# A change to a kernel

A Trainium2 kernel in raw Bass. Each change is traced through the code before it is run; then its result is given, and at the end why.

## The inputs

From the reference program:

~~~python
kernel_name = 'mk_adj_preln_d2_adj_r2_b048bf'
_drawn_inputs = setup_inputs
def setup_inputs(seed: int=0):
    np.random.seed(seed)
    _w = jnp.asarray
    def _rec_inputs():
        import jax
        import jax.numpy as jnp
        _gk = jax.random.key(seed)
        x = -0.0002928 + 1 * jax.random.normal(jax.random.fold_in(_gk, 1), (2048, 256), jnp.float32)
        _a = jax.random.bernoulli(jax.random.fold_in(_gk, 2), 0.000976562, (2048, 2048))
        _a = jnp.logical_or(_a, jnp.swapaxes(_a, -1, -2))
        _a = jnp.logical_or(_a, jnp.eye(2048, dtype=bool))
        _af = _a.astype(jnp.float32)
        _af = _af * jax.random.uniform(jax.random.fold_in(_gk, 3), (2048, 2048), jnp.float32, 0.05, 0.00012207)
        adj = _af
        return (x, adj)
    x, adj = _rec_inputs()
    def _L0_gnn_setup():
        import jax, jax.numpy as jnp
        import numpy as np
        N = 4096
        INPUT_DIM = 256
        HIDDEN_DIM = 128
        def gcn_layer(adj, x, w):
            return jax.nn.relu(adj @ (x @ w))
        key = jax.random.key(seed)
        ks = jax.random.split(key, 8)
        scale = 0.05
        X = jax.random.normal(ks[0], (N, INPUT_DIM), dtype=jnp.float32)
        adj_ = jax.random.uniform(ks[1], (N, N), dtype=jnp.float32) / N
        dims = [(INPUT_DIM, HIDDEN_DIM), (HIDDEN_DIM, HIDDEN_DIM), (HIDDEN_DIM, HIDDEN_DIM // 2), (HIDDEN_DIM // 2, HIDDEN_DIM), (HIDDEN_DIM, HIDDEN_DIM), (HIDDEN_DIM, INPUT_DIM)]
        Ws = [jax.random.normal(ks[2 + i], d, dtype=jnp.float32) * scale for i, d in enumerate(dims)]
        return {'X': X, 'adj_': adj_, 'W1': Ws[0], 'W2': Ws[1], 'W3': Ws[2], 'W4': Ws[3], 'W5': Ws[4], 'W6': Ws[5]}
    _L0_gnn_all = _L0_gnn_setup()
    _L0_gnn_in = {k: v for k, v in _L0_gnn_all.items() if k in ('W1', 'W2', 'W3', 'W4', 'W5', 'W6')}
    del _L0_gnn_all
    def _L1_gnn_setup():
        import jax, jax.numpy as jnp
        import numpy as np
        N = 4096
        IN_F = 256
        OUT_F = 256
        key = jax.random.key(seed)
        k1, k2, k3 = jax.random.split(key, 3)
        x = jax.random.normal(k1, (N, IN_F), dtype=jnp.float32)
        adj = jax.random.uniform(k2, (N, N), dtype=jnp.float32)
        W = jax.random.normal(k3, (IN_F, OUT_F), dtype=jnp.float32) * 0.1
        return {'x': x, 'adj': adj, 'W': W}
    _L1_gnn_all = _L1_gnn_setup()
    _L1_gnn_in = {k: v for k, v in _L1_gnn_all.items() if k in ('W',)}
    del _L1_gnn_all
    return {'x': x, 'adj': adj, 'L0_gnn_W1': _L0_gnn_in['W1'], 'L0_gnn_W2': _L0_gnn_in['W2'], 'L0_gnn_W3': _L0_gnn_in['W3'], 'L0_gnn_W4': _L0_gnn_in['W4'], 'L0_gnn_W5': _L0_gnn_in['W5'], 'L0_gnn_W6': _L0_gnn_in['W6'], 'L1_gnn_W': _L1_gnn_in['W']}
def setup_inputs(seed=0):
    import zlib
    import numpy as np
    out = dict(_drawn_inputs(seed))
    spreads = {}
    factors = {'L0_gnn_W1': 8.0,
     'L0_gnn_W2': 8.0,
     'L0_gnn_W3': 8.0,
     'L0_gnn_W4': 8.0,
     'L0_gnn_W5': 8.0,
     'L0_gnn_W6': 8.0}
    for name, (base, spread) in spreads.items():
        noise = np.random.default_rng([zlib.crc32(name.encode()), seed]).standard_normal(out[name].shape)
        drawn = base * np.exp(spread * noise) if base else spread * noise
        out[name] = jnp.asarray(drawn.astype(out[name].dtype))
    for name, factor in factors.items():
        out[name] = (out[name] * factor).astype(out[name].dtype)
    return out
~~~

## The kernel

This version passes the check below. Parts that the changes do not touch are left out, as marked.

~~~python
from contextlib import ExitStack
import concourse.bass as bass
from concourse import mybir
P = 128
F32 = mybir.dt.float32
F16 = mybir.dt.float16
BF16 = mybir.dt.bfloat16
I32 = mybir.dt.int32
ALU = mybir.AluOpType
ACT = mybir.ActivationFunctionType
AX = mybir.AxisListType
RMAX = bass.bass_isa.ReduceOp.max
# ... lines 13 to 22 left out
def adjacency_net(nc, x, adj, adj_t, w1, w2, w3, w4, w5, w6, w7, out):
    N, D = x.shape
    NC = N // P
    H = w1.shape[1]
    Q = w3.shape[1]
    IT = 512
    G = N // IT
    CG = IT // P
# ... lines 31 to 34 left out
    with ExitStack() as ctx:
        def sb(name, shape, dt):
            return ctx.enter_context(nc.sbuf_tensor(name, shape, dt))
        def sem(name):
            return ctx.enter_context(nc.semaphore(name))
# ... lines 40 to 47 left out
        w7s = sb("w7s", [P, 2, D], F32)
        zT = sb("zT", [P, IT], F32)
# ... lines 50 to 83 left out
        dO = sb("dO", [P, NC], F32)
        dI = sb("dI", [P, NC], F32)
        sc7 = sb("sc7", [P, 1], F32)
# ... lines 87 to 108 left out
        h_c = [flat(t, 1, F32).rearrange("p (c f) -> p c f", c=CG) for t in (z_hi, z_lo)]
        z1_h = [flat(t, 0, F32).rearrange("p (c f) -> p c f", c=NC // 2) for t in (z_hi, z_lo)]
        abs_h = [flat(t, 1, BF16) for t in (z_hi, z_lo)]
        hT = at_hi[:, :, N - IT:N].bitcast(F32)
        diag = w7s[:, :, :].bitcast(BF16)
        absw = at_lo[:, NC - 1, 0:3 * P + Q].bitcast(BF16)
        slot3 = ring[:, 3, :].bitcast(F16)
        again = (ring[:, 0, :], ring[:, 2, :])
        w7_halves = slot3[:, 0:4 * D].rearrange("p (s h n) -> p s h n", s=2, h=2)
        w6_halves = slot3[:, 4 * D:6 * D].rearrange("p (s n) -> p s n", s=2)
        x6 = ring[:, 0, 0:CG * D].rearrange("p (c f) -> p c f", c=CG)
        pT = ring[:, 1, 0:IT]
        gsrc = (pT, zT[:, :])
        gT = slot3[:, 6 * D:6 * D + 4 * IT].rearrange("p (h s n) -> p h s n", h=2, s=2)
        tH = gT[:, 0]
        mH = gT[:, 1]
        w45_halves = slot3[:, 6 * D + 4 * IT:6 * D + 4 * IT + 4 * P].rearrange("p (w s n) -> p w s n", w=2, s=2)
        tmp = ring[:, 1, IT:IT + CG * D].rearrange("p (c f) -> p c f", c=CG)
        y32 = flat(z_hi, 1, F32).rearrange("p (c f) -> p c f", c=CG)
        yI = ring[:, 0, CG * D:CG * D + 2 * IT].rearrange("p (h n) -> p h n", h=2)
        y1 = ring[:, 2, :].bitcast(F16).rearrange("p (s c f) -> p s c f", s=2, c=NC)
        def abs_of(c):
            if c in (NC - 4, NC - 3):
                return abs_h[c % 2]
            return at_lo[:, c + CG if c < NC - CG else 2 * NC - 3 - c, :].bitcast(BF16)
        def z1_of(c):
            return z1_h[c // (NC // 2)][:, c % (NC // 2), :]
        acc = ctx.enter_context(nc.psum_tensor("acc", [P, G * IT], F32))
        work = ctx.enter_context(nc.psum_tensor("work", [P, G, IT], F32))
# ... lines 138 to 143 stand in the diff
        left_in = sem("left_in")
        w_first = sem("w_first")
        w_in = sem("w_in")
        w_late = sem("w_late")
        consts = sem("consts")
        eyes = sem("eyes")
        absw_done = sem("absw_done")
        norm_mm = sem("norm_mm")
        norm_read = sem("norm_read")
        dve_step = sem("dve_step")
        pool_step = sem("pool_step")
        ln_var = sem("ln_var")
        ln_pow = sem("ln_pow")
        ln_ready = sem("ln_ready")
        xm_done = sem("xm_done")
        hT_mm = sem("hT_mm")
        hT_done = sem("hT_done")
        z1_mm = sem("z1_mm")
        z1_ready = sem("z1_ready")
        l1_mm = sem("l1_mm")
        r_mm = sem("r_mm")
        red_done = sem("red_done")
        redm_done = sem("redm_done")
        diag_ready = sem("diag_ready")
        tab_mm = sem("tab_mm")
        tab_ready = sem("tab_ready")
        z_mm = sem("z_mm")
        z_act = sem("z_act")
        z_split = sem("z_split")
# ... lines 173 to 177 left out
        t_ready = sem("t_ready")
# ... lines 179 to 193 left out
        g_hi = sem("g_hi")
        g_split = sem("g_split")
# ... lines 196 to 199 left out
        yI_copied = sem("yI_copied")
        gw_mm = sem("gw_mm")
        o_relu = sem("o_relu")
        o_done = sem("o_done")
# ... lines 204 to 208 left out
        def _(sp):
            def load_x(p):
                a, b = (0, pieces[1][1]) if p == 0 else pieces[p + 1]
                sp.dma_start(xs[:, a:b, :], x_v[:, a:b, :]).then_inc(x_in[p], 16)
            def load_columns(c):
                sp.dma_start(ring[:, c % CG, :], adj_t[c * P:(c + 1) * P, :]).then_inc(row_in[c % CG], 16)
            load_x(0)
            sp.dma_start(W1, w1.rearrange("(h p) n -> p h n", p=P)).then_inc(w_first, 16)
            sp.dma_start(ring[:, 0, 0:N // 2], adj_t[0:P, 0:N // 2]).then_inc(left_in, 16)
            sp.dma_start(ring[:, 0, N // 2:N], adj_t[0:P, N // 2:N]).then_inc(row_in[0], 16)
            load_x(1)
            load_columns(1)
            load_x(2)
            load_columns(2)
            for dst, src in ((W2, w2), (W3, w3), (W5, w5), (W4[0:Q, :], w4), (W4[Q:P, :], w4)):
                sp.dma_start(dst, src).then_inc(w_in, 16)
            load_columns(3)
            load_x(3)
            load_x(4)
            sp.dma_start(w6s[:, :], w6).then_inc(w_late, 16)
            for c in range(CG, NC):
                sp.wait_ge(l1_mm, c - CG + 1)
                sp.wait_ge(a_lo, c - CG + 1)
                load_columns(c)
            sp.wait_ge(tab_mm, G)
            sp.dma_start(w7s[:, :, :], w7.rearrange("(h p) n -> p h n", p=P)).then_inc(w_late, 16)
            sp.wait_ge(acc_done, G)
            sp.wait_ge(a_lo, NC)
            for b in range(NC):
# ... lines 238 to 244 stand in the diff
            sp.wait_ge(stored, 16 * (len(stores) - 1))
        @block.gpsimd
        def _(pool):
            nc.gpsimd.memset(half[:, :], -0.5).then_inc(consts, 1)
            nc.gpsimd.memset(ones[:, :], 1.0).then_inc(consts, 1)
            nc.gpsimd.memset(eye[:, :], 0.0).then_inc(pool_step, 1)
            pool.wait_ge(pool_step, 1)
            nc.gpsimd.affine_select(out=eye[:, :], in_=eye[:, :], compare_op=ALU.not_equal, fill=1.0, base=0,
                                    pattern=[[-1, P]], channel_multiplier=1).then_inc(consts, 1)
            nc.gpsimd.memset(mirror[:, :], MIRROR).then_inc(consts, 1)
            pool.wait_ge(consts, 4)
            pool_steps = [1]
            def pool_then(ins):
                pool_steps[0] += 1
                ins.then_inc(pool_step, 1)
                pool.wait_ge(pool_step, pool_steps[0])
            def deviations(p):
                a, b = pieces[p]
                pool.wait_ge(ln_var, p + 1)
                nc.gpsimd.tensor_tensor(rstd[:, a:b], var[:, a:b], half[:, a:b], ALU.pow).then_inc(ln_pow, 1)
            def column_scale(c):
                c = slice(c, c + 1)
                pool.wait_ge(abs_done, c.stop)
                nc.gpsimd.tensor_scalar(colz[:, c], rowsum[:, c], TINY, TO_HALF, ALU.max, ALU.mult)
                pool_then(nc.gpsimd.tensor_scalar(colk[:, c], rowsum[:, c], TINY, TO_HALF * ONE_BIT, ALU.max, ALU.mult))
                pool_then(nc.gpsimd.tensor_tensor(colz[:, c], colk[:, c], colz[:, c], ALU.subtract))
                pool_then(nc.gpsimd.tensor_tensor(ainv[:, c], colk[:, c], colz[:, c], ALU.subtract))
                nc.gpsimd.tensor_tensor(ascale[:, c].bitcast(I32), mirror[:, :], ainv[:, c].bitcast(I32),
                                        ALU.subtract).then_inc(a_scale, 1)
# ... lines 274 to 296 left out
            with pool.Fori(0, G) as g:
                pool.wait_ge(ln_var, g + (len(pieces) + 1))
                nc.gpsimd.tensor_tensor(rstd[:, bass.ds(g * CG, CG)], var[:, bass.ds(g * CG, CG)],
                                        half[:, 0:CG], ALU.pow).then_inc(ln_pow, 1)
        @block.scalar
        def _(act):
            def hT_copy(p):
                a, b = pieces[p]
                act.wait_ge(hT_mm, p + 1)
                nc.scalar.activation(hT[:, a:b, :], work01[:, 0:(b - a) * D].rearrange("p (c f) -> p c f", c=b - a),
                                     ACT.Copy).then_inc(hT_done, 1)
# ... lines 308 to 315 left out
            def high_halves(c):
                act.wait_ge(a_scale, c + 1)
                act.wait_ge(z1_mm, [k for k, (a, b) in enumerate(pieces) if a <= c < b][0] + 1)
                nc.scalar.activation(at_hi[:, c, :], ring[:, c % CG, :], ACT.Copy,
                                     scale=ascale[:, c:c + 1]).then_inc(a_hi, 1)
            def tab_copy(g):
                act.wait_ge(tab_mm, g + 1)
                nc.scalar.activation(tabrow[:, g * IT:(g + 1) * IT], work[:, TAB_BANK[g], :],
                                     ACT.Copy).then_inc(tab_ready, 1)
# ... lines 325 to 344 left out
            def z_bank(l, it, width):
                b = work[:, 0, :] if l == 5 else acc[:, bass.ds(it * IT, CG * width)]
                return b.rearrange("p (c f) -> p c f", c=CG)
            def hi(l, it, width, relu=False):
# ... lines 349 to 352 left out
                else:
                    nc.scalar.activation(z_hi[:, l % 2, bass.ds(it * CG, CG), 0:width],
                                         z_bank(l, it, width), ACT.Copy,
                                         scale=mm[:, l + 1:l + 2]).then_inc(z_act, 1)
            def row_degrees(b):
                act.wait_ge(again_in[b % 2], 16 * (b // 2) + 16)
                nc.scalar.activation(again[b % 2], again[b % 2], ACT.Copy,
                                     accum_out=degree[:, b:b + 1]).then_inc(deg_row, 1)
            def t_hi(l, it):
                act.wait_ge(t_ready, it + (4 * (l - 1) + 1))
# ... lines 363 to 368 left out
                src, scale = (zT[:, :], mm[:, 4:5]) if l == 3 else (pT, tmul4[:, 0:1])
                nc.scalar.activation(tH[:, 0, :], src, ACT.Copy, scale=scale).then_inc(t_high, 1)
            def mid_hi(it):
# ... lines 372 to 374 left out
                nc.scalar.activation(mH[:, 0, :], work[:, it, :], ACT.Relu).then_inc(mid_high, 1)
# ... lines 376 to 396 left out
                    row_degrees(CG * 3 + k)
            act.wait_ge(z_scale, 5)
            with act.Fori(0, G) as it:
                hi(5, it, P)
            def g6_high(it):
                act.wait_ge(acc_done, 4 * 5 + it + 1)
                nc.scalar.activation(gT[:, 0, 0, :], acc[:, it * IT:(it + 1) * IT], ACT.Copy,
                                     scale=gmul[:, 0:1]).then_inc(g_hi, 1)
            def normed(dst, k, r, n):
                return nc.scalar.activation(dst, xs[:, k:k + 1, :], ACT.Relu, scale=r[:, k:k + 1], bias=n[:, k:k + 1])
            act.wait_ge(w_split, 2)
            for it in range(G):
                g6_high(it)
                act.wait_ge(z_mm, it + (4 * 5 + 1))
                nc.scalar.activation(x6, work2, ACT.Relu, scale=s6[:, 0:1]).then_inc(x_relu, 1)
                act.wait_ge(ln_ready, it + 1)
                act.wait_ge(z_split, it + 4 * 5)
                for c in range(CG):
                    last = normed(tmp[:, c:c + 1, :], it * CG + c, rstd, nbias)
                last.then_inc(z_act, 1)
            def identity(it):
                if it > 0:
                    act.wait_ge(yt_mm, it)
                for c in range(CG):
                    last = normed(y32[:, c:c + 1, :], it * CG + c, rstd_i, nbias_i)
                last.then_inc(yI_done, 1)
            def identity_copy(it):
                act.wait_ge(yt_mm, it + 1)
# ... lines 425 to 440 stand in the diff
            act.wait_ge(z_split, 4 * 6)
            g_high(0, 0)
# ... lines 443 to 452 stand in the diff
            def step(ins):
                steps[0] += 1
                ins.then_inc(dve_step, 1)
                dve.wait_ge(dve_step, steps[0])
            def loop_step(ins, i, per, n):
                if per == 0:
                    step(ins)
                    return
                ins.then_inc(dve_step, 1)
                dve.wait_ge(dve_step, i * per + (steps[0] + n))
            def scale_of(l, bound, signal, count):
                step(nc.vector.tensor_scalar(bnd[:, l:l + 1], bound, TINY, TO_HALF, ALU.max, ALU.mult))
                step(nc.vector.tensor_scalar(zinv[:, l:l + 1].bitcast(I32), bnd[:, l:l + 1].bitcast(I32), EXPONENT,
                                             None, ALU.bitwise_and))
                nc.vector.reciprocal(zmul[:, l:l + 1], zinv[:, l:l + 1]).then_inc(signal, 1)
                dve.wait_ge(signal, count)
            dve.wait_ge(consts, 3)
            nc.vector.tensor_copy(eyeb[:, :], eye[:, :]).then_inc(eyes, 1)
            nc.vector.tensor_copy(onesb[:, :], ones[:, :]).then_inc(eyes, 1)
            nc.vector.tensor_tensor(eye2[:, :], eye[:, 0:Q], eye[:, Q:P], ALU.add).then_inc(eyes, 1)
            def ln_stats(p):
                a, b = pieces[p]
                dve.wait_ge(x_in[max(p - 1, 0)], 16)
                for c in range(a, b):
                    last = nc.vector.bn_stats(stat[:, c - a, :], xs[:, c, :])
                step(last)
                for c in range(a, b):
                    last = nc.vector.bn_aggr(mv[:, c, :], stat[:, c - a, :])
                step(last)
                nc.vector.tensor_scalar(var[:, a:b], mv[:, a:b, 1], EPS, None, ALU.add).then_inc(ln_var, 1)
            def centred(p):
# ... lines 484 to 486 left out
                for c in range(a, b):
                    last = nc.vector.tensor_scalar(h_c[c // CG % 2][:, c % CG, :], xs[:, c, :], mv[:, c, 0:1], 0.0,
                                                   ALU.subtract, ALU.max)
                last.then_inc(xm_done, 1)
            def z1_scaled(p):
# ... lines 492 to 494 left out
                for c in range(a, b):
                    last = nc.vector.tensor_scalar(z1_of(c), work[:, 3, (c - a) * P:(c - a + 1) * P], rstd[:, c:c + 1],
                                                   None, ALU.mult)
                last.then_inc(z1_ready, 1)
            def column_scale(c):
                c = slice(c, c + 1)
# ... lines 501 to 511 left out
            def low_halves(c):
# ... lines 513 to 515 left out
                nc.vector.scalar_tensor_tensor(out=at_lo[:, c, :], in0=ring[:, c % CG, :], scalar=ascale[:, c:c + 1],
                                               in1=at_hi[:, c, :], op0=ALU.mult, op1=ALU.subtract).then_inc(a_lo, 1)
# ... lines 518 to 533 left out
            def evacuate(l, it, relu):
# ... lines 535 to 537 left out
                src, t, d = acc[:, bass.ds(it * IT, IT)], tabrow[:, bass.ds(it * IT, IT)], pT if l == 4 else zT[:, :]
                if relu:
                    ins = nc.vector.scalar_tensor_tensor(out=d, in0=src, scalar=0.0, in1=t, op0=ALU.max, op1=ALU.mult)
                else:
                    ins = nc.vector.tensor_tensor(d, src, t, ALU.mult)
                ins.then_inc(t_ready, 1)
            def lo(l, it, width):
                dve.wait_ge(z_act, it + (4 * l - 3))
                c = bass.ds(it * CG, CG)
# ... lines 547 to 550 left out
                src = work[:, 0, :] if l == 5 else acc[:, bass.ds(it * IT, CG * width)]
                nc.vector.scalar_tensor_tensor(
                    out=dst, in0=src.rearrange("p (c f) -> p c f", c=CG),
                    scalar=mm[:, l + 1:l + 2], in1=z_hi[:, l % 2, c, 0:width], op0=ALU.mult,
                    op1=ALU.subtract).then_inc(z_split, 1)
# ... lines 556 to 585 left out
            def own_maxima():
                nc.vector.tensor_reduce(red[:, 1:2], ainv[:, :], AX.X, ALU.max)
                dve.wait_ge(r_mm, 5)
                nc.vector.tensor_reduce(red[:, 0:1], work[:, 2, :], AX.X, ALU.max).then_inc(red_done, 1)
# ... lines 590 to 601 left out
            def weight_norms():
                dve.wait_ge(norm_mm, 1)
                for l, n, width in ((2, 0, P), (3, P, Q), (5, P + Q, P), (4, 2 * P + Q, P)):
                    last = nc.vector.tensor_reduce(cnorm[:, l:l + 1], work[:, 2, n:n + width], AX.X, ALU.max)
# ... lines 606 to 657 left out
            def split(l, it):
                if l == 3:
                    dve.wait_ge(z_act, it + (4 * l - 3))
                    c = bass.ds(it * CG, CG)
                    step(nc.vector.tensor_copy(z_hi[:, 1, c, 0:Q], tmp[:, :, 0:Q]))
                    nc.vector.tensor_tensor(z_hi[:, 1, c, Q:P], tmp[:, :, 0:Q], z_hi[:, 1, c, 0:Q],
                                            ALU.subtract).then_inc(z_split, 1)
                else:
                    lo(l, it, Q if l == 2 else P)
            def t_lo(l, it):
                dve.wait_ge(t_high, 4 * (l - 3) + it + 1)
                src, scale = (zT[:, :], mm[:, 4:5]) if l == 3 else (pT, tmul4[:, 0:1])
                nc.vector.scalar_tensor_tensor(out=tH[:, 1, :], in0=src, scalar=scale, in1=tH[:, 0, :], op0=ALU.mult,
                                               op1=ALU.subtract).then_inc(t_split, 1)
            def mid_lo(it):
                dve.wait_ge(mid_high, it + 1)
                nc.vector.scalar_tensor_tensor(out=mH[:, 1, :], in0=work[:, it, :], scalar=0.0, in1=mH[:, 0, :],
                                               op0=ALU.max, op1=ALU.subtract).then_inc(mid_split, 1)
            def middle_weights():
# ... lines 677 to 682 left out
                for k, (w, room) in enumerate(((W4, W4_ROOM), (W5, W5_ROOM))):
                    step(nc.vector.tensor_scalar(w, w, wrec[:, k:k + 1], room, ALU.mult, ALU.mult))
                    step(nc.vector.tensor_copy(w45_halves[:, k, 0], w))
                    nc.vector.tensor_tensor(w45_halves[:, k, 1], w, w45_halves[:, k, 0],
                                            ALU.subtract).then_inc(w45_split, 1)
            def degrees():
                dve.wait_ge(deg_row, NC)
                nc.vector.tensor_scalar(t16[:, :], degree[:, :], 1.0, None, ALU.add).then_inc(deg_sum, 1)
            def degree_scale():
# ... lines 692 to 699 left out
                step(nc.vector.tensor_scalar(sc7[:, :], R[:, :], 1.0, gmax[:, 6:7], ALU.add, ALU.mult))
                step(nc.vector.tensor_scalar(sc7[:, :], sc7[:, :], LN_BOUND * TO_HALF, None, ALU.mult))
                step(nc.vector.tensor_scalar(g7inv[:, :].bitcast(I32), sc7[:, :].bitcast(I32), EXPONENT, None,
                                             ALU.bitwise_and))
                step(nc.vector.reciprocal(sc7[:, :], g7inv[:, :]))
                step(nc.vector.tensor_scalar(dI[:, :], dcol[:, :], sc7[:, 0:1], None, ALU.mult))
                step(nc.vector.tensor_tensor(sc7[:, :], sc7[:, :], zinv[:, 7:8], ALU.mult))
                step(nc.vector.tensor_scalar(dO[:, :], dcol[:, :], g7inv[:, 0:1], winv[:, 1:2], ALU.mult, ALU.mult))
            def late_weights():
# ... lines 709 to 720 left out
                for w, mul, halves in ((w6s[:, :], wmul[:, 0:1], w6_halves), (w7s[:, :, :], wmul[:, 1:2], w7_halves)):
                    step(nc.vector.tensor_scalar(w, w, mul, None, ALU.mult))
                    step(nc.vector.tensor_copy(halves[:, 0], w))
                    nc.vector.tensor_tensor(halves[:, 1], w, halves[:, 0], ALU.subtract).then_inc(w_split, 1)
            for l in (2, 3, 4):
                z_maximum(l, Q if l in (3, 4) else P)
                next_scale(l)
                if l == 2:
                    dve.wait_ge(w_late, 32)
                    nc.vector.tensor_reduce(wmax[:, 0:1], w6s[:, :], AX.X, ALU.max, apply_absolute_value=True)
                    nc.vector.tensor_reduce(wmax[:, 1:2], w7s[:, :, :], AX.XY, ALU.max,
                                            apply_absolute_value=True).then_inc(wmax_done, 1)
                    middle_weights()
                if l == 2:
                    with dve.Fori(0, G) as it:
                        evacuate(2, it, relu=True)
                        split(2, it)
                elif l == 3:
                    for it in range(G):
                        evacuate(3, it, relu=False)
                        t_lo(3, it)
                        split(3, it)
                else:
                    for k in range(G + 1):
                        if k < G:
                            evacuate(4, k, relu=False)
                            t_lo(4, k)
                        if k > 0:
                            split(4, k - 1)
                        if k < G:
                            mid_lo(k)
                dve.wait_ge(z_split, 4 * l)
            z_maximum(5, P)
            next_scale(5)
            for it in range(G):
                evacuate(5, it, relu=True)
                split(5, it)
                if it == 0:
                    degrees()
                if it == 1:
# ... lines 761 to 768 stand in the diff
                                               scalar=gmul[:, 0:1], in1=gT[:, 0, 0, :], op0=ALU.mult,
                                               op1=ALU.subtract).then_inc(g_split, 1)
            def x1_stats(it):
                c = slice(it * CG, it * CG + CG)
                dve.wait_ge(x_relu, it + 1)
                nc.vector.tensor_tensor(xs[:, c, :], xs[:, c, :], x6, ALU.add).then_inc(x1_done, 1)
                dve.wait_ge(x1_done, it + 1)
                for k in range(CG):
                    last = nc.vector.bn_stats(stat[:, k, :], xs[:, it * CG + k, :])
                step(last)
                for k in range(CG):
                    last = nc.vector.bn_aggr(mv[:, it * CG + k, :], stat[:, k, :])
                step(last)
                nc.vector.tensor_scalar(var[:, c], mv[:, c, 1], EPS, None, ALU.add).then_inc(ln_var, 1)
                dve.wait_ge(ln_pow, it + (len(pieces) + 1))
                nc.vector.tensor_tensor(rstd_i[:, c], rstd[:, c], dI[:, c], ALU.mult)
                step(nc.vector.tensor_tensor(rstd[:, c], rstd[:, c], dY[:, c], ALU.mult))
                nc.vector.scalar_tensor_tensor(out=nbias_i[:, c], in0=mv[:, c, 0], scalar=-1.0, in1=rstd_i[:, c],
                                               op0=ALU.mult, op1=ALU.mult)
                nc.vector.scalar_tensor_tensor(out=nbias[:, c], in0=mv[:, c, 0], scalar=-1.0, in1=rstd[:, c],
                                               op0=ALU.mult, op1=ALU.mult).then_inc(ln_ready, 1)
            def split_y(it):
                c = slice(it * CG, it * CG + CG)
                dve.wait_ge(z_act, it + (4 * 5 + 1))
                nc.vector.tensor_copy(z_hi[:, 0, c, :], tmp[:, :, 0:P])
                step(nc.vector.tensor_copy(y1[:, 0, c, :], tmp[:, :, P:D]))
                nc.vector.tensor_tensor(z_lo[:, 0, c, :], tmp[:, :, 0:P], z_hi[:, 0, c, :], ALU.subtract)
                nc.vector.tensor_tensor(y1[:, 1, c, :], tmp[:, :, P:D], y1[:, 0, c, :],
                                        ALU.subtract).then_inc(z_split, 1)
            layer_6(0)
            x1_stats(0)
            for it in range(1, G):
                layer_6(it)
# ... lines 802 to 831 stand in the diff
                for _ in range(n):
                    nc.tensor.matmul(work[:, bank, 0:P], ones[:, :], ones[:, :], start=True, stop=True)
            def transposes(p):
                a, b = pieces[p]
                pe.wait_ge(xm_done, p + 1)
                if p > 0:
                    pe.wait_ge(hT_done, p)
                if p == 5:
                    pe.wait_ge(tab_ready, 2)
                for c in range(a, b):
                    for h in range(2):
                        n = (2 * (c - a) + h) * P
                        last = nc.tensor.transpose(work01[:, n:n + P], h_c[c // CG % 2][:, c % CG, h * P:(h + 1) * P],
                                                   eye[:, :])
                last.then_inc(hT_mm, 1)
            def first_z(p):
                a, b = pieces[p]
                pe.wait_ge(hT_done, p + 1)
                if p == 0:
                    pe.wait_ge(w_first, 16)
                else:
                    pe.wait_ge(z1_ready, p)
                for c in range(a, b):
                    for h in range(2):
                        last = nc.tensor.matmul(work[:, 3, (c - a) * P:(c - a + 1) * P],
                                                hT[:, c, h * P:(h + 1) * P], W1[:, h, :], start=h == 0, stop=h == 1)
                last.then_inc(z1_mm, 1)
            def first_product(c, it):
                return nc.tensor.matmul(acc[:, it * IT:(it + 1) * IT], z1_of(c),
                                        ring[:, c % CG, it * IT:(it + 1) * IT], start=c == 0, stop=c == NC - 1)
# ... lines 862 to 872 left out
                    last = first_product(c, it)
                last.then_inc(l1_mm, 1)
            def row_sums(cs):
                for c in cs:
                    pe.wait_ge(abs_done, c + 1)
                    for t in range(G):
                        last = nc.tensor.matmul(work[32 * t:32 * t + 32, 2, :], onesb[:, 0:32],
                                                abs_of(c)[:, t * IT:(t + 1) * IT], start=c == 0, stop=c == NC - 1)
                last.then_inc(r_mm, 1)
            def tab_rows(g):
                pe.wait_ge(diag_ready, g + 1)
                pe.wait_ge(hT_done, 5 if g < 2 else 6)
                if g == 3:
                    pe.wait_ge(tab_ready, 2)
                nc.tensor.matmul(work[:, TAB_BANK[g], :], onesb[:, :], diag[:, g % 2, :], start=True,
                                 stop=True).then_inc(tab_mm, 1)
            def weight_norm_products():
                pe.wait_ge(absw_done, 1)
                nc.tensor.matmul(work[:, 2, 0:2 * P + Q], onesb[:, :], absw[:, 0:2 * P + Q], start=True, stop=True)
                nc.tensor.matmul(work[:, 2, 2 * P + Q:3 * P + Q], onesb[0:Q, :], absw[0:Q, 2 * P + Q:3 * P + Q],
                                 start=True, stop=True).then_inc(norm_mm, 1)
            def products(l, out_, j, i, first=False, last=False, n=IT):
                if l == 7:
                    zh, zl = z_hi[:, 0, j, :], z_lo[:, 0, j, :]
                elif l == 8:
                    zh, zl = y1[:, 0, j, :], y1[:, 1, j, :]
                else:
                    zh, zl = z_hi[:, (l - 1) % 2, j, :], z_lo[:, (l - 1) % 2, j, :]
                a, b = at_hi[:, j, bass.ds(i, n)], at_lo[:, j, bass.ds(i, n)]
# ... lines 902 to 914 stand in the diff
                out_, i = acc[:, it * IT:(it + 1) * IT], slice(it * IT, (it + 1) * IT)
                for j in js:
                    if z_count and j % CG == 0:
                        pe.wait_ge(z_split, z_count + j // CG)
                    if j in slots:
                        slots[j]()
                    nc.tensor.matmul(out_, z_hi[:, (l - 1) % 2, j, :], at_hi[:, j, i], start=j == 0, stop=False)
                for j in js:
                    half = slice(j % 2 * Q, j % 2 * Q + Q)
                    done = nc.tensor.matmul(out_[half, :], z_hi[:, (l - 1) % 2, j, 0:Q], at_lo[:, j, i], start=False,
                                            stop=j >= NC - 2)
                if js[-1] == NC - 1:
                    done.then_inc(acc_done, 1)
            def bank(it):
                return acc[:, bass.ds(it * IT, IT)]
            def to_nodes(l, it, w, width):
                pe.wait_ge(t_ready, it + (4 * (l - 1) + 1))
                for c in range(CG):
                    last = nc.tensor.matmul(acc[:, bass.ds(it * IT + c * width, width)], zT[:, c * P:(c + 1) * P], w,
                                            start=True, stop=True)
                last.then_inc(z_mm, 1)
            def halves_product(out_, h, c, w, start=True, stop=True):
                hi, lo = gT[:, h, 0, c * P:(c + 1) * P], gT[:, h, 1, c * P:(c + 1) * P]
                nc.tensor.matmul(out_, lo, w[:, 0], start=start, stop=False)
                nc.tensor.matmul(out_, hi, w[:, 1], start=False, stop=False)
                return nc.tensor.matmul(out_, hi, w[:, 0], start=False, stop=stop)
            def small_a(l, it):
                if l == 1:
                    to_nodes(1, it, W2, H)
                elif l == 2:
                    to_nodes(2, it, W3, Q)
                elif l == 3:
                    pe.wait_ge(t_split, it + 1)
                    for c in range(CG):
                        out_ = acc[:, it * IT + c * Q:it * IT + (c + 1) * Q]
                        nc.tensor.matmul(out_, tH[:, 1, c * P:(c + 1) * P], eye2[:, :], start=True, stop=False)
                        last = nc.tensor.matmul(out_, tH[:, 0, c * P:(c + 1) * P], eye2[:, :], start=False, stop=True)
                    last.then_inc(z_mm, 1)
                elif l == 4:
# ... lines 954 to 956 left out
                    nc.tensor.matmul(work[:, it, :], w4[:, 0], tH[:, 1, :], start=True, stop=False)
                    nc.tensor.matmul(work[:, it, :], w4[:, 1], tH[:, 0, :], start=False, stop=False)
                    nc.tensor.matmul(work[:, it, :], w4[:, 0], tH[:, 0, :], start=False, stop=True).then_inc(mid_mm, 1)
                elif l == 5:
                    pe.wait_ge(t_ready, it + (4 * 4 + 1))
                    pe.wait_ge(z_split, it + 4 * 4)
                    for c in range(CG):
                        last = nc.tensor.transpose(work[:, 0, c * P:(c + 1) * P], zT[:, c * P:(c + 1) * P], eye[:, :])
                    last.then_inc(z_mm, 1)
                elif l == 6:
                    pe.wait_ge(g_split, it + 1)
# ... lines 968 to 970 left out
            def small_b(it):
                pe.wait_ge(mid_split, it + 1)
                w5 = w45_halves[:, 1]
                for c in range(CG):
                    out_, n = acc[:, it * IT + c * P:it * IT + (c + 1) * P], slice(c * P, (c + 1) * P)
                    nc.tensor.matmul(out_, mH[:, 1, n], w5[:, 0], start=True, stop=False)
                    nc.tensor.matmul(out_, mH[:, 0, n], w5[:, 1], start=False, stop=False)
                    last = nc.tensor.matmul(out_, mH[:, 0, n], w5[:, 0], start=False, stop=True)
# ... lines 979 to 1015 left out
            def last_columns(its, cs):
                for c in cs:
                    pe.wait_ge(row_in[c % CG], 16 * (c // CG) + 16)
                for it in its:
                    for c in cs:
                        done = first_product(c, it)
                    if cs[-1] == NC - 1:
                        done.then_inc(acc_done, 1)
# ... lines 1024 to 1037 left out
            def slots(l, it, of):
                return {{3: 5, 4: 4, 6: 5 if l == 6 else 2}.get(of, 2): lambda: small_a(l, it)}
            unit(2, bank(0), 0, slots(1, G - 1, 2), z_count=1)
            with pe.Fori(1, G) as it:
                unit(2, bank(it), it * IT, slots(2, it - 1, 2))
            early, late = range(12), range(12, NC)
            narrow_unit(3, 0, {5: lambda: small_a(2, G - 1)}, z_count=5, js=early)
            narrow_unit(3, 0, z_count=5, js=late)
            for it in range(1, G):
                narrow_unit(3, it, {13: lambda: small_a(3, it - 1)})
            narrow_unit(4, 0, {11: lambda: small_a(3, G - 1)}, z_count=9, js=early)
            narrow_unit(4, 1, js=range(4))
            narrow_unit(4, 0, z_count=9, js=late)
            narrow_unit(4, 1, {15: lambda: small_a(4, 0)}, js=range(4, NC))
            narrow_unit(4, 2, {4: lambda: small_b(0), 14: lambda: small_a(4, 1)})
            narrow_unit(4, 3, {2: lambda: small_b(1), 13: lambda: small_a(4, 2)})
            unit(5, bank(0), 0, {1: lambda: small_b(2), 4: lambda: small_a(4, 3), 8: lambda: small_b(3)}, z_count=13)
            with pe.Fori(1, G) as it:
                unit(5, bank(it), it * IT, slots(5, it - 1, 5))
            unit(6, bank(0), 0, slots(5, G - 1, 6), z_count=17)
            pe.wait_ge(w_split, 2)
            unit(6, bank(1), IT, slots(6, 0, 6))
            with pe.Fori(2, G) as it:
                pe.wait_ge(x_relu, it - 1)
                unit(6, bank(it), it * IT, slots(6, it - 1, 6))
            def y_transposed(it):
                pe.wait_ge(yI_done, it + 1)
                if it > 0:
                    pe.wait_ge(yI_copied, it)
                for h in range(2):
                    for c in range(CG):
# ... lines 1069 to 1092 stand in the diff
            y_transposed(0)
# ... lines 1094 to 1100 stand in the diff
                                          10: lambda: y_transposed(1)})
# ... lines 1102 to 1107 stand in the diff
    import numpy as _np
    import concourse.bacc as _bacc
    from concourse import mybir as _mybir
    from concourse.bass_utils import run_bass_kernel_spmd as _run
    nc = _bacc.Bacc("TRN2", target_bir_lowering=False, num_devices=1)
    arrays, args = {}, []
    for name in _INS:
        a = _np.ascontiguousarray(inputs["adj"].T if name == "adj_t" else inputs[name])
        arrays[f"in_{name}"] = a
        args.append(nc.dram_tensor(f"in_{name}", a.shape, _mybir.dt.from_np(a.dtype), kind="ExternalInput").ap())
    out = nc.dram_tensor("out", arrays["in_x"].shape, _mybir.dt.float32, kind="ExternalOutput").ap()
    adjacency_net(nc, *args, out)
    return _run(nc, [arrays], core_ids=[0]).results[0]["out"]
~~~

## The check

Each version is built for the chip and then run in the instruction-level simulator with its race detector on. The run must end, and the outputs must be finite and agree with the reference within bounds. A version can fail by a data race, a semaphore race, a deadlock, NaN or inf, wrong values, a read of memory that it has not written, or a refusal by the build. The simulator fills memory that was never written with NaN and refuses most reads of bytes that still belong to an earlier tile.

## Change 1, to the kernel above

~~~diff
--- before.py
+++ after.py
@@ -138,6 +138,7 @@
         work01 = work[:, 0:2, :].rearrange("p b n -> p (b n)")
         work2 = work01.rearrange("p (c f) -> p c f", c=CG)
         last4 = [acc[:, 2 * IT:2 * IT + D], acc[:, 3 * IT:3 * IT + D], work[:, 2, 0:D], work[:, 3, 0:D]]
+        three, fourth = slice(0, 3 * P), slice(3 * P, IT)
         pieces = ((0, 1), (1, 2), (2, 4), (4, 8), (8, 12), (12, 16))
         x_in = [sem(f"x_in{p}") for p in range(len(pieces) - 1)]
         row_in = [sem(f"row_in{s}") for s in range(CG)]
@@ -238,7 +239,7 @@
                 if b >= 2:
                     sp.wait_ge(deg_row, b - 1)
                 sp.dma_start(again[b % 2], adj[b * P:(b + 1) * P, :]).then_inc(again_in[b % 2], 16)
-            stores = [CG * g for g in range(G)] + [NC - 2, NC - 1, NC]
+            stores = [CG * g for g in range(G)] + [NC - 1, NC]
             for c, d in zip(stores, stores[1:]):
                 sp.wait_ge(o_done, d)
                 sp.dma_start(out_v[:, c:d, :], xs[:, c:d, :]).then_inc(stored, 16)
@@ -425,16 +426,16 @@
                 for h in range(2):
                     last = nc.scalar.activation(yI[:, h, :], work[:, h, :], ACT.Copy)
                 last.then_inc(yI_copied, 1)
-            def g_high(it, h):
+            def g_high(it, h, n=slice(0, IT)):
                 act.wait_ge(t_ready, 4 * 5 + 2 * it + h + 1)
-                nc.scalar.activation(gT[:, h, 0, :], gsrc[h], ACT.Copy).then_inc(g_hi, 1)
-            def result_relu(it):
-                if it > 0:
-                    act.wait_ge(o_done, it * CG)
-                for c in range(CG):
-                    act.wait_ge(gw_mm, it * CG + (c + 1))
+                nc.scalar.activation(gT[:, h, 0, n], gsrc[h][:, n], ACT.Copy).then_inc(g_hi, 1)
+            def result_relu(k, chunks):
+                if k > 0:
+                    act.wait_ge(o_done, k)
+                for c in chunks:
+                    act.wait_ge(gw_mm, k + c + 1)
                     nc.scalar.activation(tmp[:, c, :], last4[c], ACT.Relu,
-                                         scale=dO[:, bass.ds(it * CG + c, 1)]).then_inc(o_relu, 1)
+                                         scale=dO[:, k + c:k + c + 1]).then_inc(o_relu, 1)
             act.wait_ge(x1_done, G)
             identity(0)
             identity_copy(0)
@@ -443,10 +444,12 @@
             for it in range(1, G):
                 g_high(it - 1, 1)
                 identity(it)
-                result_relu(it - 1)
+                result_relu((it - 1) * CG, range(CG))
                 identity_copy(it)
-                g_high(it, 0)
-            result_relu(G - 1)
+                g_high(it, 0, three if it == G - 1 else slice(0, IT))
+            g_high(G - 1, 1, three)
+            g_high(G, 0, fourth)
+            result_relu((G - 1) * CG, range(CG))
         @block.vector
         def _(dve):
             steps = [0]
@@ -761,8 +764,6 @@
                     late_weights()
                 if it == 2:
                     degree_scale()
-            def g_low(h):
-                nc.vector.tensor_tensor(gT[:, h, 1, :], gsrc[h], gT[:, h, 0, :], ALU.subtract).then_inc(g_split, 1)
             def layer_6(it):
                 dve.wait_ge(g_hi, it + 1)
                 nc.vector.scalar_tensor_tensor(out=gT[:, 0, 1, :], in0=acc[:, it * IT:(it + 1) * IT],
@@ -802,30 +803,31 @@
                 split_y(it - 1)
                 x1_stats(it)
             split_y(G - 1)
-            def a_plus_i(it, h, parts=1):
+            def a_plus_i(it, h, n=slice(0, IT), identity=None):
                 dve.wait_ge(acc_done, it * 2 + (4 * 6 + h + 1))
-                dve.wait_ge(yI_copied, it + 1)
-                for q in range(parts):
-                    at = slice(q * IT // parts, (q + 1) * IT // parts)
-                    nc.vector.scalar_tensor_tensor(out=gsrc[h][:, at], in0=acc[:, h * IT + at.start:h * IT + at.stop],
-                                                   scalar=sc7[:, 0:1], in1=yI[:, h, at], op0=ALU.mult,
-                                                   op1=ALU.add).then_inc(t_ready, 1)
-            def result(it):
-                for c in range(CG):
+                dve.wait_ge(yI_copied, (it if identity is None else identity) + 1)
+                nc.vector.scalar_tensor_tensor(out=gsrc[h][:, n], in0=acc[:, h * IT + n.start:h * IT + n.stop],
+                                               scalar=sc7[:, 0:1], in1=yI[:, h, n], op0=ALU.mult,
+                                               op1=ALU.add).then_inc(t_ready, 1)
+            def turned(it, h, n=slice(0, IT), identity=None):
+                a_plus_i(it, h, n, identity)
+                dve.wait_ge(g_hi, it * 2 + (4 + h + 1))
+                nc.vector.tensor_tensor(gT[:, h, 1, n], gsrc[h][:, n], gT[:, h, 0, n], ALU.subtract).then_inc(g_split, 1)
+            def result(it, chunks):
+                for c in chunks:
                     dve.wait_ge(o_relu, it * CG + (c + 1))
                     k = bass.ds(it * CG + c, 1)
                     nc.vector.tensor_tensor(xs[:, k, :], xs[:, k, :], tmp[:, c:c + 1, :], ALU.add).then_inc(o_done, 1)
             with dve.Fori(0, G - 1) as it:
                 for h in range(2):
-                    a_plus_i(it, h)
-                    dve.wait_ge(g_hi, it * 2 + (4 + h + 1))
-                    g_low(h)
-                result(it)
-            a_plus_i(G - 1, 0)
-            dve.wait_ge(g_hi, 4 + 2 * G - 1)
-            g_low(0)
-            a_plus_i(G - 1, 1, parts=2)
-            result(G - 1)
+                    turned(it, h)
+                result(it, range(CG))
+            for h in range(2):
+                turned(G - 1, h, three)
+            turned(G, 0, fourth, G - 1)
+            result(G - 1, range(3))
+            a_plus_i(G, 1, fourth, G - 1)
+            result(G - 1, range(3, CG))
         @block.tensor
         def _(pe):
             def keep_warm(n, bank):
@@ -902,13 +904,13 @@
                 nc.tensor.matmul(out_, zh, b, start=first, stop=False)
                 nc.tensor.matmul(out_, zl, a, start=False, stop=False)
                 return nc.tensor.matmul(out_, zh, a, start=False, stop=last)
-            def unit(l, out_, i, slots={}, z_count=None, js=range(NC)):
+            def unit(l, out_, i, slots={}, z_count=None, js=range(NC), n=IT):
                 for j in js:
                     if z_count and j % CG == 0:
                         pe.wait_ge(z_split, z_count + j // CG)
                     if j in slots:
                         slots[j]()
-                    done = products(l, out_, j, i, first=j == 0, last=j == NC - 1)
+                    done = products(l, out_, j, i, first=j == 0, last=j == NC - 1, n=n)
                 if js[-1] == NC - 1:
                     done.then_inc(acc_done, 1)
             def narrow_unit(l, it, slots={}, z_count=None, js=range(NC)):
@@ -1069,24 +1071,21 @@
                         last = nc.tensor.transpose(work[:, h, c * P:(c + 1) * P], y32[:, c, h * P:(h + 1) * P],
                                                    eye[:, :])
                 last.then_inc(yt_mm, 1)
-            def last_product(it, h):
+            def last_product(it, h, chunks=range(CG)):
                 pe.wait_ge(g_split, it * 2 + (4 + 1 + h))
-                for c in range(CG):
+                for c in chunks:
                     done = halves_product(last4[c], h, c, w7_halves[:, :, h], start=h == 0, stop=h == 1)
                     if h == 1:
                         done.then_inc(gw_mm, 1)
             def very_last_product():
-                for c in range(CG):
-                    if c % 2 == 0:
-                        pe.wait_ge(t_ready, 4 * 5 + 2 * G + c // 2)
-                    nc.tensor.matmul(last4[c], zT[:, c * P:(c + 1) * P], w7s[:, 1, :], start=False,
-                                     stop=True).then_inc(gw_mm, 1)
+                pe.wait_ge(t_ready, 4 * 5 + 2 * G + 2)
+                nc.tensor.matmul(last4[CG - 1], zT[:, fourth], w7s[:, 1, :], start=False, stop=True).then_inc(gw_mm, 1)
             def last_small():
                 pe.wait_ge(x_relu, G - 1)
                 small_a(6, G - 1)
-            def next_first_product(it):
+            def next_first_product(it, chunks=range(CG)):
                 pe.wait_ge(o_relu, it * CG)
-                last_product(it, 0)
+                last_product(it, 0, chunks)
             unit(7, bank(0), 0, {5: last_small}, z_count=4 * 5 + 1, js=early)
             unit(8, bank(1), 0, js=early)
             pe.wait_ge(x_relu, G)
@@ -1094,7 +1093,7 @@
             pe.wait_ge(z_split, 4 * 6)
             unit(7, bank(0), 0, js=late)
             unit(8, bank(1), 0, js=late)
-            for it in range(1, G):
+            for it in range(1, G - 1):
                 pe.wait_ge(t_ready, 4 * 5 + 2 * it - 1)
                 if it == 1:
                     unit(7, bank(0), IT, {2: lambda: last_product(0, 0), 5: lambda: last_product(0, 1),
@@ -1102,6 +1101,14 @@
                 else:
                     unit(7, bank(0), it * IT, {6: lambda: last_product(it - 1, 1), 10: lambda: y_transposed(it)})
                 unit(8, bank(1), it * IT, {7: lambda: next_first_product(it)})
+            it = G - 1
+            a, n = it * IT, three.stop
+            pe.wait_ge(t_ready, 4 * 5 + 2 * it - 1)
+            unit(7, acc[:, three], a, {8: lambda: last_product(it - 1, 1), 13: lambda: y_transposed(it)}, n=n)
+            unit(8, acc[:, IT:IT + n], a, {9: lambda: next_first_product(it, range(3))}, n=n)
+            unit(7, acc[:, fourth], a + n, n=P)
+            unit(8, acc[:, IT + n:2 * IT], a + n, {1: lambda: last_product(it, 1, range(3)),
+                                                   10: lambda: last_product(it + 1, 0, range(3, CG))}, n=P)
             very_last_product()
 _INS = ["x", "adj", "adj_t", "L0_gnn_W1", "L0_gnn_W2", "L0_gnn_W3", "L0_gnn_W4", "L0_gnn_W5", "L0_gnn_W6", "L1_gnn_W"]
 def kernel(**inputs):
~~~

### Trace

1. The diff, in order.
 - `three` = columns 0:384, `fourth` = 384:512.
 - `stores` becomes [0,4,8,12,15,16].
 - `g_high` takes a column range; `result_relu` takes a chunk base `k` and chunks. The ACT tail becomes `g_high(3,0,three)`, `g_high(3,1,three)`, `g_high(4,0,fourth)`, `result_relu(12, ...)`.
 - DVE: `g_low` goes; `a_plus_i` takes a range and an identity index; `turned` is new; the tail is split into three/fourth (t_ready, g_hi, g_split, o_done; acc banks 0 and 1, pT, zT, gT).
 - PE: `unit` takes `n`; `last_product` takes chunks; `very_last_product` handles chunk 3 only; the it = 3 pass becomes four units on acc banks 0 and 1.

2. t_ready. It stands at 20 before the tail. The loop `dve.Fori(0, G - 1)` gives 21..26. Then `turned(3,0)` gives 27, `turned(3,1)` 28, `turned(4,0)` 29 and `a_plus_i(4,1)` 30. ACT waits `4 * 5 + 2 * it + h + 1`: 27, 28 and 29 for its last three calls. PE's last wait is `4 * 5 + 2 * G + 2` = 30. All agree.

3. g_hi and g_split. Layer 6 leaves each at 4, and the loop brings each to 10. ACT then raises g_hi to 11, 12, 13; `turned` waits `it * 2 + (4 + h + 1)`: 11, 12, 13. g_split follows as 11, 12, 13. PE waits `it * 2 + (4 + 1 + h)`: 11 for (3,0), 12 for (3,1), 13 for (4,0). The removed `g_low` leaves no orphan wait.

4. acc_done. It is 24 after layer 6, and passes 0, 1, 2 give 25..30. The four new units each end with j = 15, giving 31, 32, 33, 34. DVE waits `it * 2 + (4 * 6 + h + 1)`: 31, 32, then 33 for (4,0) and 34 for (4,1). `yI_copied` is asked for `identity + 1` = 4 in the last two, not 5, and `identity_copy(3)` supplies 4.

5. gw_mm, o_relu and o_done. `last_product(2,1)` brings gw_mm to 12. `last_product(3,1,range(3))` gives 13, 14, 15, and the very last matmul 16. `result_relu(12, ...)` waits o_done 12, then gw_mm 13..16. DVE waits o_relu 13..15, then 16 after `a_plus_i(4,1)`. Stores wait o_done 4, 8, 12, 15, 16: five stores, and the final wait `16 * (len(stores) - 1)` is 80. Chunks 12..14 are complete at 15.

6. Can the queues block in a circle? PE unit 7/three slot 8 needs g_split 10, from loop trip 2. Slot 13, `y_transposed(3)`, needs yI_done 4 and yI_copied 3; ACT's `identity(3)` precedes `result_relu(8)`, which needs gw_mm 9..12, given at slot 8. Unit 8/three slot 9 needs o_relu 12 and g_split 11; DVE `turned(3,0)` needs acc_done 31, already given, and `g_high(3,0)`. Unit 8/fourth slot 1 needs 12, whose inputs are acc_done 32 and g_hi 12. Slot 10 needs 13, whose inputs are acc_done 33 and g_hi 13. DVE then waits o_relu 13..15: the matmuls are at slot 1, and ACT has passed `g_high(4,0)`. `a_plus_i(4,1)` needs acc_done 34, which PE reaches without DVE's later work. No cycle.

7. Buffers. Does `g_high(3,1,three)` overwrite gT half 1 while PE reads it? `last_product(2,1)` sits in unit 7/three, and the writer waits t_ready 28, behind acc_done 32. Closed. Half 0: `last_product(2,0)` ran in unit 8 of pass 2, before 31. `turned(4,0,fourth)` writes columns 384:512 while `last_product(3,0,range(3))` reads 0:384: disjoint. `very_last_product` reads `zT[:, fourth]`, written by `a_plus_i(4,1,fourth)` before t_ready 30. ACT's previous reader of `zT[:, fourth]`, `g_high(2,1)`, was awaited through g_hi 10.

8. Output groups. Chunks 0..2: `last_product(3,0,range(3))` opens with start, `last_product(3,1,range(3))` adds and stops. Chunk 3: `last_product(4,0,range(3, CG))` opens `last4[3]` (work bank 3), and the fp32 matmul with `w7s[:, 1, :]` closes it. ACT finished the old `last4[3]` before o_relu 12, awaited at slot 9. ACT's reads of chunks 0..2 are in acc banks 2, 3 and work bank 2, away from work bank 3. No open group shares a bank with another's start.

9. Bank 0. Unit 7/fourth starts with `start=True` in bank 0, columns 384:512. Has DVE finished reading columns 0:384? Slot 9 of unit 8/three waited g_split 11, which follows `a_plus_i(3,0,three)`. Ordered. Unit 7/three had t_ready 25 awaited, for pass 2's read; bank 1's earlier read is behind g_split 10.

10. Bank 1. Unit 8/fourth writes `acc[:, IT + n:2 * IT]`, columns 384:512 of bank 1. Its first slot is j = 1, so the three matmuls of j = 0 are issued without g_split 12 or t_ready 28. The DVE read of bank 1, columns 0:384, in `turned(3,1,three)` waits acc_done 32 and yI_copied 4. Nothing printed orders this read before j = 0. The bytes are disjoint, and `start=True` clears bits, not data (the Trainium skill, "PSUM"), so no value is harmed and no later accumulation into 0:384 exists. The same page warns that an engine pair in one bank × quadrant at the same moment collides even at disjoint columns.

11. Can they coincide? Between acc_done 32 and j = 0 stand unit 7/fourth's 48 matmuls of 128 columns, about 56 ns each warm (the Trainium skill, "TensorE: Matmul & The Clock Gate"), some 2.7 µs. DVE has passed `turned(3,0)` before slot 9 of the preceding unit, so it is ready at 32; 384 columns at 0.96 GHz plus the fixed cost is about 0.5 µs. The accesses do not meet in time. Only a detector that wants an ordering per bank, not per byte or per moment, would object.

12. Legality and values. Moving widths 384 and 128 stay within one bank. `bass.ds(i, n)` stays inside 2048: 1536+384 and 1920+128. dO and sc7 scaling match the other passes, and the half-split weights were already used for h = 1 there.

13. Weighing: counts, buffers, groups and progress all close. The riskiest access is j = 0 of unit 8/fourth in bank 1, closed for bytes by columns 384:512 against 0:384 and in time by unit 7/fourth, but by no semaphore. The forecast is a pass, with a bank-level race report as the serious alternative.

Verdict before the run: it passes the check (chance of passing: 62 in 100).

### Result

The version failed with a data race.

~~~text
PsumBankConflict: PSUM bank conflict (core 0): PE WRITE(acc) and the earlier DVE READ(acc) both use PSUM bank 1, partitions 0-31, and nothing orders them: the earlier instruction is DVE instruction #357 and engine PE is only synchronized with DVE instructions through #356.
Prior Instruction I-1396 : DVE TensorScalarPtr wait:S[yI_copied]>=4 out=[dt.float32@zT_set:[[512, 128], [1, 384]]] in=[dt.float32@acc_set+512:[[2048, 128], [1, 384]], dt.float32@sc7_set:[[1, 128], [1, 1]], dt.float32@ring_set+1536:[[8192, 128], [1, 384]]] op0=AluOpType.mult reverse0=False op1=AluOpType.add reverse1=False apply_transpose=False is_tensor_scalar_addr=False is_scalar_tensor_tensor=True is_tensor_tensor_scan=False negate_second_output=False  update:S[t_ready]++1
Current Instruction I-3536 :  PE Matmult out=[dt.float32@acc_set+896:[[2048, 128], [1, 128]]] in=[dt.float16@at_lo_set+1920:[[32768, 128], [1, 128]], dt.float16@ring_set+8192:[[16384, 128], [1, 128]]] start_tensor_calc=True stop_tensor_calc=False tile_size=(128, 128) tile_position=(0, 0) 
~~~

## Trying a fix

Step 10 found it. DVE #357 (I-1396) is `turned(3,1,three)` reading `acc_set+512`; I-3536 is unit 8/fourth's j = 0 matmul into `acc_set+896`, both bank 1. PE needs t_ready 28 before that unit; step 11's timing argument supplies no ordering.

~~~diff
--- before.py
+++ after.py
@@ -1108,4 +1108,5 @@
             unit(8, acc[:, IT:IT + n], a, {9: lambda: next_first_product(it, range(3))}, n=n)
             unit(7, acc[:, fourth], a + n, n=P)
+            pe.wait_ge(t_ready, 4 * 5 + 2 * it + 2)
             unit(8, acc[:, IT + n:2 * IT], a + n, {1: lambda: last_product(it, 1, range(3)),
                                                    10: lambda: last_product(it + 1, 0, range(3, CG))}, n=P)
~~~

The wait asks for 28, which DVE gives on finishing its read of bank 1, so every matmul of unit 8/fourth follows it. DVE needs only acc_done 32, yI_copied 4 and g_hi 11 to get there, all supplied by earlier PE work, so no circle forms. Bank 0 is already ordered by g_split 11 and unit 8/three by g_split 10. The remaining risk is a later fault that this report hid, likely in an output bank or the last stores. Chance of passing: 90 in 100.

The patched version passed the check.

The run confirms that the wait for t_ready 28 orders bank 1's read before the fourth unit. This cures the fault, keeps the change's column split and gives up only the overlap of j = 0 with that read; it was not run on a chip. The forecast's "all supplied by earlier PE work" is false: ACT raises yI_copied and g_hi, and its "needs only" omits o_relu 12. No other printed place needs mending.

## Why change 1 failed

Between two engines the check keeps order by PSUM bank and 32-partition quadrant, not by byte, as the message shows; the PSUM page also asks for a guard by bank × quadrant. Before the change, each bank 1 unit of passes 1 to 3 followed a `unit(7, ...)` holding `last_product(it - 1, 1)`, whose g_split wait covered the DVE read.

A chip would collide only if the accesses coincide. By the trace's estimate they lie about 2 µs apart, which no semaphore guarantees.

The trace in hindsight. Step 10 reached the exact pair: "Nothing printed orders this read before j = 0". Step 11 then set it aside with durations, letting distance in time stand for an order. The check runs a race detector and fails a version for "a data race", and the page cited in step 10 says to guard by bank × quadrant, not by address. Both were available before the run, so step 13 should have forecast the race instead of calling it an alternative.

The change put a second bank 1 unit in the last pass and left the wait that covers the read between them, g_split 12, in slot 1, after that unit's first three matmuls. The bank 0 argument of step 9 holds, and the counts of steps 2 to 5 recompute to the same numbers.

To carry over. When a PSUM bank is split by columns between successive matmul units, find semaphore waits issued before the first matmul of the later unit that cover every earlier access by another engine to that bank in the 32-partition quadrants the matmul writes; disjoint columns or estimated time gaps do not replace it.
